# A change to a kernel

A Trainium2 kernel in raw Bass. Each change is traced through the code before it is run; then its result is given, and at the end why.

## The inputs

From the reference program:

~~~python
kernel_name = 'mk_adj_preln_d2_adj_r2_772926'
_drawn_inputs = setup_inputs
def setup_inputs(seed: int=0):
    np.random.seed(seed)
    _w = jnp.asarray
    def _rec_inputs():
        import jax
        import jax.numpy as jnp
        _gk = jax.random.key(seed)
        x = -0.0005207 + 1.001 * jax.random.normal(jax.random.fold_in(_gk, 1), (8192, 128), jnp.float32)
        _a = jax.random.bernoulli(jax.random.fold_in(_gk, 2), 0.000976562, (8192, 8192))
        _a = jnp.logical_or(_a, jnp.swapaxes(_a, -1, -2))
        _a = jnp.logical_or(_a, jnp.eye(8192, dtype=bool))
        _af = _a.astype(jnp.float32)
        adj = _af
        return (x, adj)
    x, adj = _rec_inputs()
    def _L0_gnn_setup():
        import jax, jax.numpy as jnp
        import numpy as np
        N = 4096
        IN_F = 128
        OUT_F = 128
        ATTN_DIM = 2
        NEG_INF = -1e+18
        key = jax.random.key(seed)
        k1, k2, k3, k4, k5 = jax.random.split(key, 5)
        node_feats = jax.random.normal(k1, (N, IN_F), dtype=jnp.float32)
        Ahat = (jax.random.uniform(k2, (N, N)) < 0.01).astype(jnp.float32)
        Ahat = Ahat.at[jnp.arange(N), jnp.arange(N)].set(1.0)
        bound_w = 1.0 / np.sqrt(IN_F)
        bound_wa = 1.0 / np.sqrt(OUT_F)
        bound_a = 1.0 / np.sqrt(2 * ATTN_DIM)
        w = jax.random.uniform(k3, (IN_F, OUT_F), minval=-bound_w, maxval=bound_w, dtype=jnp.float32)
        w_a = jax.random.uniform(k4, (OUT_F, ATTN_DIM), minval=-bound_wa, maxval=bound_wa, dtype=jnp.float32)
        a = jax.random.uniform(k5, (2 * ATTN_DIM, 1), minval=-bound_a, maxval=bound_a, dtype=jnp.float32)
        return {'node_feats': node_feats, 'Ahat': Ahat, 'w': w, 'w_a': w_a, 'a': a}
    _L0_gnn_all = _L0_gnn_setup()
    _L0_gnn_in = {k: v for k, v in _L0_gnn_all.items() if k in ('w', 'w_a', 'a')}
    del _L0_gnn_all
    def _L1_gnn_setup():
        import jax, jax.numpy as jnp
        import numpy as np
        N, F_IN, F_OUT = (4096, 128, 128)
        key = jax.random.key(seed)
        k1, k2, k3, k4 = jax.random.split(key, 4)
        X = jax.random.normal(k1, (N, F_IN), dtype=jnp.float32)
        A = jax.random.uniform(k2, (N, N), dtype=jnp.float32)
        W = jax.random.normal(k3, (F_OUT, F_IN), dtype=jnp.float32) * (1.0 / np.sqrt(F_IN))
        b = jax.random.normal(k4, (F_OUT,), dtype=jnp.float32) * 0.01
        return {'X': X, 'A': A, 'W': W, 'b': b}
    _L1_gnn_all = _L1_gnn_setup()
    _L1_gnn_in = {k: v for k, v in _L1_gnn_all.items() if k in ('W', 'b')}
    del _L1_gnn_all
    return {'x': x, 'adj': adj, 'L0_gnn_w': _L0_gnn_in['w'], 'L0_gnn_w_a': _L0_gnn_in['w_a'], 'L0_gnn_a': _L0_gnn_in['a'], 'L1_gnn_W': _L1_gnn_in['W'], 'L1_gnn_b': _L1_gnn_in['b']}
def setup_inputs(seed=0):
    import zlib
    import numpy as np
    out = dict(_drawn_inputs(seed))
    spreads = {}
    factors = {'L0_gnn_w_a': 8.0, 'L0_gnn_a': 8.0, 'L1_gnn_b': 6.058}
    for name, (base, spread) in spreads.items():
        noise = np.random.default_rng([zlib.crc32(name.encode()), seed]).standard_normal(out[name].shape)
        drawn = base * np.exp(spread * noise) if base else spread * noise
        out[name] = jnp.asarray(drawn.astype(out[name].dtype))
    for name, factor in factors.items():
        out[name] = (out[name] * factor).astype(out[name].dtype)
    return out
~~~

## The kernel

This version passes the check below.

~~~python
from contextlib import ExitStack
import math
import numpy as np
import concourse.bass as bass
from concourse import mybir
F32, F16, BF16 = mybir.dt.float32, mybir.dt.float16, mybir.dt.bfloat16
U8, U16, U32, I32 = mybir.dt.uint8, mybir.dt.uint16, mybir.dt.uint32, mybir.dt.int32
ALU = mybir.AluOpType
ACT = mybir.ActivationFunctionType
AX = mybir.AxisListType
P = 128
N = 8192
D = 128
T = N // P
BL = 4
SB = T // BL
IW = BL * P
CT = 4
CH = T // CT
OCT = 8
NSTAGE = 4
NMASK = 4
EPS = 1e-5
LOG2E = float(np.float32(1.0 / math.log(2.0)))
LN2_HI = float(np.float32(0.693359375))
LN2_LO = float(np.float32(math.log(2.0) - 0.693359375))
ROUND = float(3 << 22)
TOP = 60
BUCKETS = 4
LOW = TOP - 30 * BUCKETS + 1
M_SCALE = 1024.0
SPREAD = (30 * BUCKETS - 1) * math.log(2.0) - 1.5
NV0 = 2 * D + 2 + BUCKETS
BOUND = 2.0 ** 14 / (math.sqrt(D) * 1.42)
GROUPS = [(0, 1, 0), (1, 1, 0), (2, 1, 1), (3, 1, 1)] + [(2 * p, 2, p) for p in range(2, SB // 2)]
EARLY = [(e + 1) // 2 for e in range(SB - 1)] + [0]
FIRST_L1 = 1
ROW_STEPS = 5
PLACES = {0: [], 1: [13], 2: [-1, 13], 3: [-1, 7, 13], 4: [-1, 3, 7, 13], 5: [-1, 3, 7, 10, 13],
          6: [-1, 3, 3, 7, 10, 13], 7: [-1, 3, 3, 7, 7, 11, 13]}
ROW_PLACES = {
    "act": [dict(evac=0, low=1, sqrt=2, relu=3, store=4, turn=6, high=9),
            dict(evac=2, low=1, sqrt=4, relu=5, store=6, turn=8, high=12)],
    "dve": [dict(low=1, sums=1, stats=2, scales=3, v=9), dict(low=1, sums=2, stats=3, scales=4, v=11)],
    "pe": [dict(turn=5, weigh=7), dict(turn=5, weigh=7)],
}
LATE = 2
def row_parts(engine, octets, c):
    return [k for k, at in ROW_PLACES[engine][octets >= LATE].items() if at == c]
LATE_OCTETS = [(s, o) for s in range(SB) for o in range(EARLY[s], SB // 2)]
def row_order(engine):
    return sorted(ROW_PLACES[engine][0], key=ROW_PLACES[engine][0].get)
def octets_before(s, first, octets):
    return sum(k // 2 for k in range(first)) + (s - first) * octets
def octets_through_late(s):
    return sum(EARLY) + sum(SB // 2 - o for o in EARLY[:s + 1])
def build(nc, ins, outs):
    adj, x_in, w_in, wT_in, waT_in, a_in, WT_in, b_in = ins
    out = outs
    att_dram = nc.dram_tensor("att_scratch", (P, SB, BL, D), F32, kind="Internal").ap()
    y_dram = nc.dram_tensor("y_scratch", (P, SB, BL, D), F32, kind="Internal").ap()
    ctx = ExitStack()
    def sb(name, shape, dt):
        return ctx.enter_context(nc.sbuf_tensor(name, shape, dt))
    def sem(name):
        return ctx.enter_context(nc.semaphore(name))
    bits = sb("bits", [P, SB, OCT * IW], U8)
    V0 = sb("V0", [P, T, NV0], F16)
    V1 = sb("V1", [P, T, 2 * D], F16)
    stage = sb("stage", [P, NSTAGE, CT * IW], F32)
    mask = sb("mask", [P, NMASK, CT * IW], BF16)
    byte = sb("byte", [P, 2, CT * IW], U8)
    unp = sb("unp", [P, 2, 2, OCT * IW // 2], F16)
    ev = sb("ev", [P, BL, NV0], F32)
    num = sb("num", [P, BL, D], F32)
    xb = sb("xb", [P, BL, D], F32)
    yb = sb("yb", [P, BL, D], F32)
    low = sb("low", [P, BL, D], F32)
    ident = sb("ident", [P, P], F32)
    ident2 = sb("ident2", [P, P], F16)
    WT = sb("WT", [P, D], F32)
    bias = sb("bias", [P, D], F32)
    meanh = sb("meanh", [P, D], F32)
    scale2 = sb("scale2", [P, T], F32)
    dall = sb("dall", [P, T], F32)
    sig = sb("sig", [P, 8], F32)
    cw = sb("cw", [P, BUCKETS], F32)
    den = sb("den", [P, BL], F32)
    cprod = sb("cprod", [P, BL, BUCKETS], F32)
    zero_row = sb("zero_row", [P, BL], F32)
    cnt = sb("cnt", [P, BL], F32)
    rden = sb("rden", [P, BL], F32)
    bst = sb("bst", [P, BL, 6], F32)
    bmv = sb("bmv", [P, BL, 2], F32)
    sq = sb("sq", [P, 2 * BL], F32)
    rs = sb("rs", [P, 2 * BL], F32)
    nbias = sb("nbias", [P, BL], F32)
    dsig = sb("dsig", [P, BL], F32)
    dback = sb("dback", [P, BL], F32)
    wide_f = sb("wide_f", [P, 1], I32)
    attg = sb("attg", [P, BL, D], F32)
    one = sb("one", [P, 1], F32)
    low_half = bits[:, 0:SB // 2, :].rearrange("p s n -> p (s n)").bitcast(F32)
    high_half = bits[:, SB // 2:SB, :].rearrange("p s n -> p (s n)").bitcast(F32)
    H = low_half.rearrange("p (t f) -> p t f", f=D)
    X = high_half.rearrange("p (t f) -> p t f", f=D)
    v1f = V1[:, :, :].rearrange("p t f -> p (t f)").bitcast(F32)
    hT = [v1f[:, 512 * k:512 * k + 512] for k in range(2)]
    at = [1024]
    def small(n):
        a = at[0]
        at[0] += n
        return v1f[:, a:a + n]
    ones = small(P)
    wG = small(D + 1)
    wTt = small(D)
    waT = small(D)
    a2 = small(1)
    wa2 = small(1)
    wsq = small(2 * D)
    cmax = small(2)
    st = small(T * 6).rearrange("p (t k) -> p t k", k=6)
    mv = small(T * 2).rearrange("p (t k) -> p t k", k=2)
    sd = small(T)
    rstd = small(T)
    epsc = small(1)
    f = small(T)
    kf = small(T)
    r1 = small(T)
    m = small(T)
    mS = small(T)
    ext = small(2)
    ext_all = small(2)
    kall = ext_all[:, 0:1]
    spread = small(1)
    ke = small(T)
    sbit = small(T).bitcast(I32)
    w15 = [small(T) for _ in range(BUCKETS)]
    q1 = [small(T) for _ in range(BUCKETS)]
    q2 = [small(T) for _ in range(BUCKETS)]
    fs = small(T)
    nf1 = small(1)
    unpF = unp[:, :, :, :].rearrange("p a b n -> p (a b n)").bitcast(F32)
    maskF = mask[:, :, :].rearrange("p a n -> p (a n)").bitcast(F32)
    g_adj = unpF[:, 0:CT * IW]
    g_max, g_shift, g_exp, g_prob = [unpF[:, CT * IW + k * IW:CT * IW + (k + 1) * IW] for k in range(4)]
    g_diag, g_tmp = maskF[:, 0:IW], maskF[:, IW:2 * IW]
    g_h = maskF[:, 2 * IW:2 * IW + D + 1]
    g_col, g_den = maskF[:, 1200:1200 + BL], maskF[:, 1216:1216 + BL]
    g_zero = maskF[:, 1232:1232 + BL]
    ps0 = ctx.enter_context(nc.psum_tensor("ps0", [P, BL, 512], F32))
    ps1 = ctx.enter_context(nc.psum_tensor("ps1", [P, 2, 512], F32))
    psT = ctx.enter_context(nc.psum_tensor("psT", [P, 512], F32))
    psH = ctx.enter_context(nc.psum_tensor("psH", [P, 512], F32))
    setT = [psT, psH]
    setH = [ps0[:, 0:2, :], ps0[:, 2:4, :]]
    weights_in = sem("weights_in")
    x_part = [sem(f"x_part{q}") for q in range(4)]
    pool_consts = sem("pool_consts")
    vec_consts = sem("vec_consts")
    std_done = sem("std_done")
    w_mm = sem("w_mm")
    g_cp = sem("g_cp")
    tr_done = sem("tr_done")
    hT_done = sem("hT_done")
    hp_mm = sem("hp_mm")
    hp_cp = sem("hp_cp")
    hp_cp2 = sem("hp_cp2")
    centred = sem("centred")
    norm_sqrt = sem("norm_sqrt")
    mean_mm = sem("mean_mm")
    mean_cp = sem("mean_cp")
    rstd_done = sem("rstd_done")
    var_done = sem("var_done")
    norms_done = sem("norms_done")
    wsq_done = sem("wsq_done")
    frac_done = sem("frac_done")
    kmax_done = sem("kmax_done")
    v0_cols = sem("v0_cols")
    vec_step = sem("vec_step")
    exp_done = sem("exp_done")
    kall_done = sem("kall_done")
    v0_f32 = sem("v0_f32")
    v0_hi = sem("v0_hi")
    v0_lo = sem("v0_lo")
    wide_known = sem("wide_known")
    g_free = sem("g_free")
    g_landed = sem("g_landed")
    g_vec = sem("g_vec")
    g_maxed = sem("g_maxed")
    g_turned = sem("g_turned")
    g_diag_ready = sem("g_diag_ready")
    g_spread = sem("g_spread")
    g_arg = sem("g_arg")
    g_exped = sem("g_exped")
    g_ready = sem("g_ready")
    g_mm = sem("g_mm_rows")
    g_att = sem("g_att")
    g_stored = sem("g_stored")
    att_loaded = sem("att_loaded")
    att_used = sem("att_used")
    adj_landed = [sem(f"adj_landed{k}") for k in range(NSTAGE)]
    mask_ready = sem("mask_ready")
    byte_ready = sem("byte_ready")
    packed = sem("packed")
    l0_done = sem("l0_done")
    unpacked = sem("unpacked")
    l1_octet = sem("l1_octet")
    x_loaded = sem("x_loaded")
    ev_ready = sem("ev_ready")
    row_step = sem("row_step")
    z_ready = sem("z_ready")
    xz_ready = sem("xz_ready")
    x1_ready = sem("x1_ready")
    sq_ready = sem("sq_ready")
    sqrt_done = sem("sqrt_done")
    rs_ready = sem("rs_ready")
    h_ready = sem("h_ready")
    rowT_done = sem("rowT_done")
    rowT_copied = sem("rowT_copied")
    rowW_done = sem("rowW_done")
    v_ready = sem("v_ready")
    v1_hi = sem("v1_hi")
    v1_ready = sem("v1_ready")
    l1_low = sem("l1_low")
    l1_scaled = sem("l1_scaled")
    biased = sem("biased")
    zrow_done = sem("zrow_done")
    rstat_done = sem("rstat_done")
    rs_recip = sem("rs_recip")
    dall_done = sem("dall_done")
    l1_sum = sem("l1_sum")
    y_ready = sem("y_ready")
    y_stored = sem("y_stored")
    tail_x = [sem(f"tail_x{k}") for k in range(2)]
    tail_low = sem("tail_low")
    tail_sum = sem("tail_sum")
    tail_scaled = sem("tail_scaled")
    tail_out = sem("tail_out")
    out_stored = [sem(f"out_stored{k}") for k in range(2)]
    def wait(eng, s, value):
        if not isinstance(value, int) or value > 0:
            eng.wait_ge(s, value)
    def superblocks(eng, body):
        for first, count, octets in GROUPS:
            if count == 1:
                body(first, first, octets)
            else:
                with eng.Fori(first, first + count) as s:
                    body(s, first, octets)
    def wide(v):
        return v.unsqueeze(2).broadcast_to([P, v.shape[1], D])
    def per_block(v):
        return v.unsqueeze(1).broadcast_to([P, BL, D])
    def tail_ps(s):
        return ps0[:, 2 * (s % 2):2 * (s % 2) + 2, :]
    def tail_part(s):
        return ev[:, :, D * (s % 2):D * (s % 2) + D]
    def copy_products(copy, g):
        src = setH[g % 2][:, :, 0:2 * (D + 1)].rearrange("p a (b f) -> p a b f", b=2)
        copy(H[:, 4 * g:4 * g + 4, :].rearrange("p (a b) f -> p a b f", b=2), src[:, :, :, 0:D])
        copy(f[:, 4 * g:4 * g + 4].rearrange("p (a b) -> p a b", b=2), src[:, :, :, D]).then_inc(
            hp_cp if g < 8 else hp_cp2, 1)
    V1s = V1[:, :, :].rearrange("p (s b) f -> p s b f", b=BL)
    dalls = dall[:, :].rearrange("p (s b) -> p s b", b=BL)
    block = ctx.enter_context(nc.Block())
    @block.sync
    def _(sp):
        for q in range(4):
            sp.dma_start(X[:, 16 * q:16 * q + 16, :],
                         x_in[:, 4 * q:4 * q + 4].rearrange("p s b f -> p (s b) f")).then_inc(x_part[q], 16)
            if q == 0:
                for dst, src in [(wG[:, 0:D], w_in), (wTt, wT_in), (waT[0:2, :], waT_in), (a2[0:2, :], a_in),
                                 (WT[:, :], WT_in), (bias[:, :], b_in)]:
                    sp.dma_start(dst, src).then_inc(weights_in, 16)
        for c in range(NSTAGE):
            sp.dma_start(stage[:, c, :], adj[0, c]).then_inc(adj_landed[c], 16)
        sp.wait_ge(wide_known, 1)
        wide_sp = sp.value_load(wide_f[0:1, 0:1], min_val=0, max_val=1)
        with sp.If(wide_sp > 0):
            with sp.Fori(0, SB) as s:
                for sweep in range(2):
                    with sp.Fori(0, CH) as c:
                        sp.wait_ge(g_free, 2 * CH * s + CH * sweep + c + 1)
                        sp.dma_start(g_adj, adj[s, c]).then_inc(g_landed, 16)
                sp.wait_ge(g_att, s + 1)
                sp.dma_start(att_dram[:, s], attg[:, :, :]).then_inc(g_stored, 16)
            sp.wait_ge(g_stored, 16 * SB + 1)
        def body(s, first, octets):
            for c in range(CH):
                n = CH * s + c
                if not (isinstance(s, int) and n < NSTAGE):
                    wait(sp, mask_ready, n - NSTAGE + 1)
                    wait(sp, byte_ready, n - NSTAGE + 1)
                    sp.dma_start(stage[:, c % NSTAGE, :], adj[s, c]).then_inc(adj_landed[c % NSTAGE], 16)
                if c == 13:
                    wait(sp, biased, s)
                    sp.dma_start(xb[:, :, :], x_in[:, s]).then_inc(x_loaded, 16)
                    with sp.If(wide_sp > 0):
                        wait(sp, att_used, s)
                        sp.dma_start(attg[:, :, :], att_dram[:, s]).then_inc(att_loaded, 16)
        superblocks(sp, body)
        for s in range(SB + 2):
            if s < SB:
                if s == 0:
                    sp.wait_ge(y_stored, 16 * SB)
                    sp.wait_ge(v1_ready, SB)
                if s >= 2:
                    sp.wait_ge(out_stored[s % 2], 16 * (s // 2))
                sp.dma_start([xb, num][s % 2][:, :, :], y_dram[:, s]).then_inc(tail_x[s % 2], 16)
            if 1 <= s <= SB:
                sp.wait_ge(tail_out, s)
                sp.dma_start(out[:, s - 1], [xb, num][(s - 1) % 2][:, :, :]).then_inc(out_stored[(s - 1) % 2], 16)
        for k in range(2):
            sp.wait_ge(out_stored[k], 16 * SB // 2)
    @block.gpsimd
    def _(pool):
        nc.gpsimd.memset(ident[:], 0.0).then_inc(pool_consts, 1)
        nc.gpsimd.memset(one[:, :], 1.0)
        pool.wait_ge(pool_consts, 1)
        nc.gpsimd.affine_select(out=ident[:], in_=ident[:], compare_op=ALU.not_equal, fill=1.0, base=0,
                                pattern=[[-1, P]], channel_multiplier=1).then_inc(pool_consts, 1)
        for b in range(BUCKETS):
            nc.gpsimd.memset(cw[:, b:b + 1], 2.0 ** -(TOP - 14 - 30 * b)).then_inc(pool_consts, 1)
        for q in range(4):
            pool.wait_ge(var_done, q + 1)
            nc.gpsimd.tensor_tensor(X[:, 16 * q:16 * q + 16, :], X[:, 16 * q:16 * q + 16, :],
                                    mv[:, 16 * q:16 * q + 16, 0].unsqueeze(2).broadcast_to([P, 16, D]),
                                    ALU.subtract).then_inc(centred, 1)
        pool.wait_ge(kmax_done, 1)
        nc.gpsimd.partition_all_reduce(ext_all, ext, P, bass.bass_isa.ReduceOp.max).then_inc(kall_done, 1)
        for q in range(4):
            pool.wait_ge(v0_hi, q + 1)
            nc.gpsimd.tensor_tensor(V0[:, 16 * q:16 * q + 16, D:2 * D], X[:, 16 * q:16 * q + 16, :],
                                    V0[:, 16 * q:16 * q + 16, 0:D], ALU.subtract).then_inc(v0_lo, 1)
        def rows(s):
            e = s - 1
            if not (isinstance(s, int) and s - 2 < FIRST_L1):
                pool.wait_ge(l1_sum, s - 2)
                nc.gpsimd.tensor_tensor(low[:, :, :], low[:, :, :], wide(dback[:, :]), ALU.mult).then_inc(l1_scaled, 1)
                pool.wait_ge(l1_scaled, s - 2)
                nc.gpsimd.tensor_tensor(yb[:, :, :], yb[:, :, :], low[:, :, :], ALU.add).then_inc(y_ready, 1)
            pool.wait_ge(z_ready, e + 1)
            if isinstance(s, int):
                pool.wait_ge(mean_cp, 1)
            nc.gpsimd.tensor_tensor(ev[:, :, 0:D], wide(zero_row[:, :]), per_block(meanh[:, :]),
                                    ALU.mult).then_inc(zrow_done, 1)
            with pool.If(wide_pool > 0):
                pool.wait_ge(att_loaded, 16 * (e + 1))
                pool.wait_ge(row_step, ROW_STEPS * (e + 1))
                nc.gpsimd.tensor_tensor(num[:, :, :], attg[:, :, :],
                                        one[:, :].unsqueeze(2).broadcast_to([P, BL, D]), ALU.mult).then_inc(att_used, 1)
                pool.wait_ge(att_used, e + 1)
            pool.wait_ge(x_loaded, 16 * (e + 1))
            pool.wait_ge(zrow_done, e + 1)
            nc.gpsimd.tensor_tensor(xb[:, :, :], xb[:, :, :], ev[:, :, 0:D], ALU.add).then_inc(xz_ready, 1)
            pool.wait_ge(h_ready, e + 1)
            wait(pool, y_stored, 16 * e)
            nc.gpsimd.tensor_tensor(yb[:, :, :], xb[:, :, :], per_block(bias[:, :]), ALU.add).then_inc(biased, 1)
            pool.wait_ge(v1_hi, e + 1)
            nc.gpsimd.tensor_tensor(V1s[:, e, :, D:2 * D], num[:, :, :], V1s[:, e, :, 0:D],
                                    ALU.subtract).then_inc(v1_ready, 1)
        pool.wait_ge(wide_known, 1)
        wide_pool = pool.value_load(wide_f[0:1, 0:1], min_val=0, max_val=1)
        rows(1)
        rows(2)
        with pool.Fori(3, SB + 1) as s:
            rows(s)
    @block.scalar
    def _(act):
        act.wait_ge(vec_consts, 3)
        for g in range(16):
            act.wait_ge(tr_done, g + 1)
            if g >= 2:
                act.wait_ge(hp_mm, g - 1)
            nc.scalar.activation(hT[g % 2], setT[g % 2][:, :], ACT.Relu).then_inc(hT_done, 1)
            if 1 <= g <= 8:
                act.wait_ge(hp_mm, g)
                copy_products(nc.scalar.copy, g - 1)
        act.wait_ge(var_done, 4)
        nc.scalar.activation(sd, mv[:, :, 1], ACT.Sqrt, bias=epsc).then_inc(std_done, 1)
        act.wait_ge(norms_done, 1)
        nc.scalar.activation(cmax, cmax, ACT.Sqrt).then_inc(norm_sqrt, 1)
        act.wait_ge(frac_done, 1)
        nc.scalar.activation(m, r1, ACT.Exp).then_inc(exp_done, 1)
        def high_parts(q):
            sl = slice(16 * q, 16 * q + 16)
            act.wait_ge(v0_f32, q + 1)
            nc.scalar.activation(V0[:, sl, 0:D], X[:, sl, :], ACT.Copy).then_inc(v0_hi, 1)
        high_parts(0)
        act.wait_ge(wide_known, 1)
        with act.If(act.value_load(wide_f[0:1, 0:1], min_val=0, max_val=1) > 0):
            with act.Fori(0, SB * T) as k:
                act.wait_ge(g_arg, k + 1)
                nc.scalar.activation(g_exp, g_exp, ACT.Exp).then_inc(g_exped, 1)
        def rows(s, part, before):
            e = s - 1
            if part == "evac":
                act.wait_ge(l0_done, CH * (e + 1))
                wait(act, rowW_done, e)
                nc.scalar.activation(ev[:, :, :], ps0[:, :, 0:NV0], ACT.Copy).then_inc(ev_ready, 1)
            if part == "low" and not (isinstance(s, int) and s - 2 < FIRST_L1):
                act.wait_ge(l1_octet, before)
                wait(act, y_ready, s - 3)
                nc.scalar.activation(low[:, :, :].rearrange("p (a b) f -> p a b f", b=2),
                                     ps1[:, :, :].rearrange("p a (b f) -> p a b f", b=2)[:, :, :, D:2 * D],
                                     ACT.Copy).then_inc(l1_low, 1)
            if part == "sqrt":
                act.wait_ge(sq_ready, e + 1)
                nc.scalar.activation(rs[:, :], sq[:, :], ACT.Sqrt).then_inc(sqrt_done, 1)
            if part == "relu":
                act.wait_ge(rs_ready, e + 1)
                for b in range(BL):
                    last = nc.scalar.activation(num[:, b, :], xb[:, b, :], ACT.Relu, bias=nbias[:, b:b + 1],
                                                scale=rs[:, b:b + 1])
                last.then_inc(h_ready, 1)
            if part == "store" and not (isinstance(s, int) and s < 2):
                if isinstance(s, int) and s == 2:
                    act.wait_ge(biased, 1)
                else:
                    act.wait_ge(y_ready, s - 2)
                act.dma_start(y_dram[:, s - 2], yb[:, :, :]).then_inc(y_stored, 16)
            if part == "turn":
                act.wait_ge(rowT_done, e + 1)
                nc.scalar.activation(ev[:, :, 0:D], psT[:, :].rearrange("p (b f) -> p b f", b=BL),
                                     ACT.Copy).then_inc(rowT_copied, 1)
            if part == "high":
                act.wait_ge(v_ready, e + 1)
                nc.scalar.activation(V1s[:, e, :, 0:D], num[:, :, :], ACT.Copy).then_inc(v1_hi, 1)
        def body(s, first, octets):
            for c in range(CH):
                n = CH * s + c
                act.wait_ge(adj_landed[c % NSTAGE], 4 * 16 * s + 16 * (c // NSTAGE + 1))
                if isinstance(s, int) and s == 0 and 1 <= c < 4:
                    high_parts(c)
                if c < 2:
                    if isinstance(s, int) and s == 0 and c == 0:
                        act.wait_ge(mean_mm, 1)
                        act.wait_ge(v0_f32, 1)
                    dst = bits[:, s, c * CT * IW:(c + 1) * CT * IW]
                else:
                    wait(act, packed, 14 * s + (c - 2) - 1)
                    dst = byte[:, c % 2, :]
                nc.scalar.activation(dst.rearrange("p (a l r) -> p a r l", l=P, r=2),
                                     stage[:, c % NSTAGE, :].rearrange("p (a r l) -> p a r l", l=P, r=2),
                                     ACT.Copy).then_inc(byte_ready, 1)
                if not (isinstance(s, int) and s == 0):
                    for part in row_parts("act", octets, c):
                        rows(s, part, octets_before(s, first, octets))
        superblocks(act, body)
        for part in row_order("act"):
            rows(SB, part, sum(EARLY))
        act.wait_ge(biased, SB)
        act.dma_start(y_dram[:, SB - 1], yb[:, :, :]).then_inc(y_stored, 16)
        for s in range(SB):
            act.wait_ge(l1_octet, octets_through_late(s))
            if s >= 2:
                act.wait_ge(tail_out, s - 1)
            nc.scalar.activation(tail_part(s).rearrange("p (a b) f -> p a b f", b=2),
                                 tail_ps(s).rearrange("p a (b f) -> p a b f", b=2)[:, :, :, D:2 * D],
                                 ACT.Copy).then_inc(tail_low, 1)
    @block.tensor
    def _(pe):
        pe.wait_ge(weights_in, 96)
        nc.tensor.matmul(ps1[:, 0, 0:1], waT[0:2, :], a2[0:2, :], start=True, stop=True).then_inc(w_mm, 1)
        pe.wait_ge(g_cp, 1)
        nc.tensor.matmul(ps1[:, 0, 1:2], wTt, wa2, start=True, stop=True).then_inc(w_mm, 1)
        pe.wait_ge(wsq_done, 2)
        pe.wait_ge(vec_consts, 3)
        nc.tensor.matmul(ps1[:, 1, 0:2 * D], ones, wsq, start=True, stop=True).then_inc(w_mm, 1)
        pe.wait_ge(pool_consts, 2)
        pe.wait_ge(g_cp, 2)
        for g in range(17):
            if g < 16:
                pe.wait_ge(centred, g // 4 + 1)
                if g >= 2:
                    pe.wait_ge(hT_done, g - 1)
                for b in range(4):
                    last = nc.tensor.transpose(setT[g % 2][:, b * P:(b + 1) * P], X[:, 4 * g + b, :], ident[:, :])
                last.then_inc(tr_done, 1)
            if g:
                k = g - 1
                pe.wait_ge(hT_done, k + 1)
                if k >= 2:
                    pe.wait_ge(*((hp_cp, k - 1) if k < 10 else (hp_cp2, k - 9)))
                for b in range(4):
                    last = nc.tensor.matmul(setH[k % 2][:, b // 2, (b % 2) * (D + 1):(b % 2 + 1) * (D + 1)],
                                            hT[k % 2][:, b * P:(b + 1) * P], wG, start=(b % 2 == 0), stop=(b % 2 == 1),
                                            skip_group_check=True)
                last.then_inc(hp_mm, 1)
        pe.wait_ge(rstd_done, 1)
        pe.wait_ge(hp_cp2, 8)
        for t in range(T):
            last = nc.tensor.matmul(ps1[:, 0, 128:256], rstd[:, t:t + 1].broadcast_to([P, P]), H[:, t, :],
                                    start=(t == 0), stop=(t == T - 1))
            if t in (7, T - 1):
                last.then_inc(mean_mm, 1)
        pe.wait_ge(wide_known, 1)
        with pe.If(pe.value_load(wide_f[0:1, 0:1], min_val=0, max_val=1) > 0):
            with pe.Fori(0, SB) as s:
                pe.wait_ge(g_maxed, s + 1)
                for b in range(BL):
                    last = nc.tensor.transpose(psT[:, b * P:(b + 1) * P], g_max[:, b * P:(b + 1) * P], ident[:, :])
                last.then_inc(g_turned, 1)
                pe.wait_ge(g_diag_ready, s + 1)
                nc.tensor.matmul(psH[:, :], ones, g_diag, start=True, stop=True).then_inc(g_spread, 1)
                def tile(k, begin, end):
                    pe.wait_ge(g_ready, T * s + k + 1)
                    for b in range(BL):
                        last = nc.tensor.matmul(ps0[:, b, 0:D + 1], g_prob[:, b * P:(b + 1) * P], g_h,
                                                start=begin, stop=end)
                    last.then_inc(g_mm, 1)
                tile(0, True, False)
                with pe.Fori(1, T - 1) as k:
                    tile(k, False, False)
                tile(T - 1, False, True)
        pe.wait_ge(v0_cols, 1)
        def chunk(s, c):
            n = CH * s + c
            pe.wait_ge(mask_ready, n + 1)
            for t in range(CT):
                k = CT * c + t
                for b in range(BL):
                    last = nc.tensor.matmul(ps0[:, b, 0:NV0], mask[:, c % NMASK, t * IW + b * P:t * IW + (b + 1) * P],
                                            V0[:, k, :], start=(k == 0), stop=(k == T - 1))
            last.then_inc(l0_done, 1)
        def octet(sums, count, o, slot, begin, end):
            pe.wait_ge(unpacked, count + 1)
            for t in range(OCT):
                for b in range(BL):
                    last = nc.tensor.matmul(sums[:, b // 2, (b % 2) * 2 * D:(b % 2 + 1) * 2 * D],
                                            unp[:, slot, b % 2, t * 256 + (b // 2) * P:t * 256 + (b // 2 + 1) * P],
                                            V1[:, OCT * o + t, :], start=(begin and t == 0 and b % 2 == 0),
                                            stop=(end and t == OCT - 1), skip_group_check=True)
            return last
        def rows(s, part):
            e = s - 1
            if part == "turn":
                pe.wait_ge(h_ready, e + 1)
                for b in range(BL):
                    last = nc.tensor.transpose(psT[:, b * P:(b + 1) * P], num[:, b, :], ident[:, :])
                last.then_inc(rowT_done, 1)
            if part == "weigh":
                pe.wait_ge(rowT_copied, e + 1)
                wait(pe, v_ready, e)
                for b in range(BL):
                    last = nc.tensor.matmul(psH[:, b * P:(b + 1) * P], ev[:, b, 0:D], WT[:, :],
                                            start=(b == 0), stop=(b == BL - 1), skip_group_check=True)
                last.then_inc(rowW_done, 1)
        def body(s, first, octets):
            for c in range(CH):
                if c == 0:
                    take(s, first, octets, -1)
                    if isinstance(s, int) and s == 0:
                        pe.wait_ge(v0_lo, 1)
                    else:
                        pe.wait_ge(ev_ready, s)
                if isinstance(s, int) and s == 0 and c % 4 == 0 and c:
                    pe.wait_ge(v0_lo, c // 4 + 1)
                chunk(s, c)
                if not (isinstance(s, int) and s == 0):
                    for part in row_parts("pe", octets, c):
                        rows(s, part)
                take(s, first, octets, c)
        def take(s, first, octets, c):
            for o, at in enumerate(PLACES[octets]):
                if at == c:
                    if isinstance(s, int) and s - 2 < FIRST_L1:
                        pe.wait_ge(mean_cp, 1)
                    elif o == 0:
                        pe.wait_ge(l1_sum, s - 2)
                    pe.wait_ge(v1_ready, 2 * o + 2)
                    octet(ps1, octets_before(s, first, octets) + o, o, o % 2, o == 0, o == octets - 1).then_inc(l1_octet, 1)
        superblocks(pe, body)
        for count, (s, o) in enumerate(LATE_OCTETS, sum(EARLY)):
            if o == EARLY[s]:
                wait(pe, tail_sum, s - 1)
                if s == 0:
                    pe.wait_ge(ev_ready, SB)
                for b in range(BL):
                    if s == SB - 1:
                        pe.wait_ge(v1_ready, SB)
                    nc.tensor.matmul(tail_ps(s)[:, b // 2, (b % 2) * 2 * D:(b % 2 + 1) * 2 * D], ident2[:, :],
                                     V1[:, BL * s + b, :], start=(b % 2 == 0), stop=False, skip_group_check=True)
            if (s, o) == (0, SB // 2 - 1):
                pe.wait_ge(v1_ready, SB)
            octet(tail_ps(s), count, o, count % 2, False, o == SB // 2 - 1).then_inc(l1_octet, 1)
            for part in {(0, 3): ["turn"], (0, 5): ["weigh"]}.get((s, o), ()):
                rows(SB, part)
    def own_maxima(dve):
        steps = 3 * T + 6
        f_of = f.rearrange("p (c t) -> p c t", t=CT)
        fs_of = fs.rearrange("p (c t) -> p c t", t=CT)
        rstd_of = rstd.rearrange("p (c t) -> p c t", t=CT)
        H_of = H.rearrange("p (c t) f -> p c t f", t=CT)
        def step(ins, n):
            ins.then_inc(g_vec, 1)
            dve.wait_ge(g_vec, n)
        step(nc.vector.tensor_scalar(nf1, ext_all[:, 1:2], 1.0, None, ALU.add), 1)
        nc.vector.tensor_scalar(fs, f, nf1, 0.5, ALU.add, ALU.max).then_inc(g_vec, 1)
        nc.vector.memset(g_max, 0.0).then_inc(g_vec, 1)
        nc.vector.memset(g_h[:, D:D + 1], 1.0).then_inc(g_free, 1)
        nc.vector.memset(g_den, 0.0).then_inc(g_mm, 1)
        nc.vector.memset(g_col, 0.0).then_inc(g_stored, 1)
        with dve.Fori(0, SB) as s:
            at = steps * s + 3
            with dve.Fori(0, CH) as c:
                dve.wait_ge(g_landed, 16 * (2 * CH * s + c) + 16)
                for t in range(CT):
                    n = at + 2 * CT * c + 2 * t
                    dve.wait_ge(g_vec, n)
                    step(nc.vector.tensor_scalar(g_tmp, g_adj[:, t * IW:(t + 1) * IW], 0.0, fs_of[:, c, t:t + 1],
                                                 ALU.is_gt, ALU.mult), n + 1)
                    step(nc.vector.tensor_tensor(g_max, g_max, g_tmp, ALU.max), n + 2)
                nc.vector.memset(g_zero, 0.0).then_inc(g_free, 1)
            nc.vector.memset(g_den, 0.0).then_inc(g_maxed, 1)
            at = at + 2 * T
            dve.wait_ge(g_turned, s + 1)
            step(nc.vector.tensor_reduce(g_col, psT[:, :].rearrange("p (b f) -> p b f", b=BL), AX.X, ALU.max), at + 1)
            nc.vector.tensor_tensor(g_diag.rearrange("p (b f) -> p b f", b=BL), per_block(ident[:, :]), wide(g_col),
                                    ALU.mult).then_inc(g_diag_ready, 1)
            dve.wait_ge(g_spread, s + 1)
            nc.vector.tensor_scalar(g_shift, psH[:, :], -1.0, nf1, ALU.mult, ALU.add).then_inc(g_vec, 1)
            at = at + 2
            with dve.Fori(0, CH) as c:
                dve.wait_ge(g_landed, 16 * (2 * CH * s + CH + c) + 16)
                for t in range(CT):
                    k = CT * c + t
                    dve.wait_ge(g_vec, at + k)
                    nc.vector.tensor_scalar(g_exp, g_shift, f_of[:, c, t:t + 1], 20.0, ALU.add,
                                            ALU.min).then_inc(g_arg, 1)
                    dve.wait_ge(g_mm, T * s + k + 1)
                    nc.vector.tensor_scalar(g_h[:, 0:D], H_of[:, c, t, :], rstd_of[:, c, t:t + 1], None,
                                            ALU.mult).then_inc(g_vec, 1)
                    dve.wait_ge(g_exped, T * s + k + 1)
                    dve.wait_ge(g_vec, at + k + 1)
                    nc.vector.scalar_tensor_tensor(g_prob, g_adj[:, t * IW:(t + 1) * IW], 0.0, g_exp, ALU.is_gt,
                                                   ALU.mult).then_inc(g_ready, 1)
                    dve.wait_ge(g_ready, T * s + k + 1)
                nc.vector.memset(g_zero, 0.0).then_inc(g_free, 1)
            at = at + T
            dve.wait_ge(g_mm, T * s + T + 1)
            step(nc.vector.tensor_scalar(g_zero, ps0[:, :, D], 0.0, None, ALU.is_equal), at + 1)
            step(nc.vector.tensor_tensor(g_den, g_zero, ps0[:, :, D], ALU.add), at + 2)
            step(nc.vector.reciprocal(g_den, g_den), at + 3)
            dve.wait_ge(g_stored, 16 * s + 1)
            nc.vector.tensor_tensor(attg[:, :, :], ps0[:, :, 0:D], wide(g_den), ALU.mult).then_inc(g_att, 1)
            dve.wait_ge(g_att, s + 1)
            nc.vector.memset(g_max, 0.0).then_inc(g_vec, 1)
    @block.vector
    def _(dve):
        steps = [0]
        def link(ins):
            steps[0] += 1
            ins.then_inc(vec_step, 1)
            dve.wait_ge(vec_step, steps[0])
        nc.vector.memset(ones, 1.0).then_inc(vec_consts, 1)
        nc.vector.memset(epsc, EPS).then_inc(vec_consts, 1)
        dve.wait_ge(pool_consts, 2)
        nc.vector.tensor_scalar(ident2[:, :], ident[:, :], 2.0, None, ALU.mult).then_inc(vec_consts, 1)
        def stats(q):
            dve.wait_ge(x_part[q], 16)
            for t in range(16 * q, 16 * q + 16):
                last = nc.vector.bn_stats(st[:, t, :], X[:, t, :])
            link(last)
            for t in range(16 * q, 16 * q + 16):
                last = nc.vector.bn_aggr(mv[:, t, :], st[:, t, :])
            last.then_inc(var_done, 1)
        stats(0)
        dve.wait_ge(weights_in, 96)
        nc.vector.tensor_tensor(wsq[:, 0:D], wG[:, 0:D], wG[:, 0:D], ALU.mult).then_inc(wsq_done, 1)
        nc.vector.tensor_tensor(wsq[:, D:2 * D], WT[:, :], WT[:, :], ALU.mult).then_inc(wsq_done, 1)
        dve.wait_ge(w_mm, 1)
        nc.vector.tensor_copy(wa2, ps1[:, 0, 0:1]).then_inc(g_cp, 1)
        dve.wait_ge(w_mm, 2)
        nc.vector.tensor_copy(wG[:, D:D + 1], ps1[:, 0, 1:2]).then_inc(g_cp, 1)
        stats(1)
        dve.wait_ge(w_mm, 3)
        for k in range(2):
            link(nc.vector.tensor_reduce(cmax[:, k:k + 1], ps1[:, 1, k * D:(k + 1) * D], AX.X, ALU.max))
        nc.vector.tensor_scalar(cmax, cmax, 1e-30, None, ALU.max).then_inc(norms_done, 1)
        stats(2)
        stats(3)
        for g in range(8, 16):
            dve.wait_ge(hp_mm, g + 1)
            copy_products(nc.vector.tensor_copy, g)
        dve.wait_ge(std_done, 1)
        nc.vector.reciprocal(rstd, sd).then_inc(rstd_done, 1)
        dve.wait_ge(norm_sqrt, 1)
        link(nc.vector.reciprocal(sig[:, 6:8], cmax))
        link(nc.vector.tensor_scalar(sig[:, 6:8], sig[:, 6:8], BOUND, None, ALU.mult))
        link(nc.vector.tensor_scalar(sig[:, 0:2].bitcast(U32), sig[:, 6:8].bitcast(U32), 0x7F800000, None,
                                     ALU.bitwise_and))
        link(nc.vector.tensor_scalar(sig[:, 2:3], sig[:, 0:1], 1.0 / M_SCALE, None, ALU.mult))
        link(nc.vector.reciprocal(sig[:, 3:4], sig[:, 1:2]))
        link(nc.vector.tensor_scalar(sig[:, 4:5], sig[:, 3:4], 0.5, None, ALU.mult))
        dve.wait_ge(rstd_done, 1)
        dve.wait_ge(hp_cp, 8)
        dve.wait_ge(hp_cp2, 8)
        link(nc.vector.tensor_tensor(f, f, rstd, ALU.mult))
        link(nc.vector.tensor_scalar(kf, f, LOG2E, ROUND, ALU.mult, ALU.add))
        link(nc.vector.tensor_scalar(kf, kf, -ROUND, None, ALU.add))
        link(nc.vector.tensor_reduce(ext[:, 1:2], f, AX.X, ALU.min))
        link(nc.vector.tensor_scalar(ext[:, 1:2], ext[:, 1:2], -1.0, None, ALU.mult))
        nc.vector.tensor_reduce(ext[:, 0:1], kf, AX.X, ALU.max).then_inc(kmax_done, 1)
        link(nc.vector.scalar_tensor_tensor(r1, kf, -LN2_HI, f, ALU.mult, ALU.add))
        nc.vector.scalar_tensor_tensor(r1, kf, -LN2_LO, r1, ALU.mult, ALU.add).then_inc(frac_done, 1)
        dve.wait_ge(exp_done, 1)
        link(nc.vector.scalar_tensor_tensor(mS, m, sig[:, 0:1], rstd, ALU.mult, ALU.mult))
        def scaled_products(q):
            sl = slice(16 * q, 16 * q + 16)
            nc.vector.tensor_tensor(X[:, sl, :], H[:, sl, :], wide(mS[:, sl]), ALU.mult).then_inc(v0_f32, 1)
        scaled_products(0)
        link(nc.vector.tensor_scalar(m, m, M_SCALE, None, ALU.mult))
        link(nc.vector.tensor_copy(V0[:, :, 2 * D], m))
        nc.vector.tensor_tensor(V0[:, :, 2 * D + 1], m, V0[:, :, 2 * D], ALU.subtract)
        dve.wait_ge(kall_done, 1)
        link(nc.vector.scalar_tensor_tensor(spread, kall, math.log(2.0), ext_all[:, 1:2], ALU.mult, ALU.add))
        nc.vector.tensor_scalar(wide_f[:, :], spread, SPREAD, None, ALU.is_gt).then_inc(wide_known, 1)
        link(nc.vector.tensor_scalar(ke, kf, kall, float(TOP), ALU.subtract, ALU.add))
        link(nc.vector.tensor_scalar(ke, ke, float(LOW), None, ALU.max))
        link(nc.vector.tensor_scalar(sbit, ke, 127.0, float(2 ** 23), ALU.add, ALU.mult))
        link(nc.vector.tensor_copy(scale2[:, :].bitcast(I32), sbit))
        for b in range(BUCKETS):
            last = nc.vector.tensor_scalar(w15[b], ke, -1.0, float(TOP - 14 - 30 * b + 15), ALU.mult, ALU.add)
        link(last)
        for b in range(BUCKETS):
            last = nc.vector.scalar_tensor_tensor(q1[b], w15[b], 1.0, w15[b], ALU.is_ge, ALU.mult)
        link(last)
        for b in range(BUCKETS):
            last = nc.vector.scalar_tensor_tensor(q2[b], w15[b], 30.0, q1[b], ALU.is_le, ALU.mult)
        link(last)
        for b in range(BUCKETS):
            last = nc.vector.tensor_scalar(V0[:, :, 2 * D + 2 + b].bitcast(U16), q2[b], 1024.0, None, ALU.mult)
        last.then_inc(v0_cols, 1)
        dve.wait_ge(wide_known, 1)
        with dve.If(dve.value_load(wide_f[0:1, 0:1], min_val=0, max_val=1) > 0):
            own_maxima(dve)
        def pack(s, c):
            if c < 2:
                return
            dve.wait_ge(byte_ready, CH * s + c + 1)
            if c >= 4:
                dve.wait_ge(packed, 14 * s + (c - 2) - 1)
            dst = bits[:, s, (c % 2) * CT * IW:(c % 2 + 1) * CT * IW].bitcast(U32)
            nc.vector.scalar_tensor_tensor(dst, byte[:, c % 2, :].bitcast(U32), c // 2, dst,
                                           ALU.logical_shift_left, ALU.bitwise_or).then_inc(packed, 1)
        def unpack(s, o, slot, free):
            wait(dve, l1_octet, free)
            for par in range(2):
                shift = 14 - o - 8 * par
                last = nc.vector.tensor_scalar(
                    unp[:, slot, par, :].bitcast(U32), bits[:, s, :].bitcast(U32), abs(shift), 0x40004000,
                    ALU.logical_shift_left if shift >= 0 else ALU.logical_shift_right, ALU.bitwise_and)
            last.then_inc(unpacked, 1)
        def rows(s, part):
            e = s - 1
            def step(ins, k):
                ins.then_inc(row_step, 1)
                dve.wait_ge(row_step, ROW_STEPS * e + k)
            if part == "sums":
                dve.wait_ge(ev_ready, e + 1)
                wait(dve, v1_ready, e)
                nc.vector.tensor_tensor(cprod[:, :, :], ev[:, :, 2 * D + 2:NV0],
                                        cw[:, :].unsqueeze(1).broadcast_to([P, BL, BUCKETS]), ALU.mult)
                step(nc.vector.tensor_tensor(den[:, :], ev[:, :, 2 * D], ev[:, :, 2 * D + 1], ALU.add), 1)
                step(nc.vector.tensor_reduce(cnt[:, :], cprod[:, :, :], AX.X, ALU.add), 2)
                nc.vector.tensor_tensor(num[:, :, :], ev[:, :, 0:D], ev[:, :, D:2 * D], ALU.add)
                step(nc.vector.tensor_scalar(zero_row[:, :], cnt[:, :], 0.0, None, ALU.is_equal), 3)
                nc.vector.scalar_tensor_tensor(den[:, :], den[:, :], sig[:, 2:3], zero_row[:, :], ALU.mult,
                                               ALU.add).then_inc(z_ready, 1)
                dve.wait_ge(z_ready, e + 1)
                step(nc.vector.reciprocal(rden[:, :], den[:, :]), 4)
                step(nc.vector.tensor_tensor(num[:, :, :], num[:, :, :], wide(rden[:, :]), ALU.mult), 5)
            if part == "stats":
                dve.wait_ge(xz_ready, e + 1)
                nc.vector.scalar_tensor_tensor(xb[:, :, :], num[:, :, :], 0.0, xb[:, :, :], ALU.max,
                                               ALU.add).then_inc(x1_ready, 1)
                dve.wait_ge(x1_ready, e + 1)
                for b in range(BL):
                    last = nc.vector.bn_stats(bst[:, b, :], xb[:, b, :])
                last.then_inc(rstat_done, 1)
                dve.wait_ge(rstat_done, 2 * e + 1)
                nc.vector.tensor_scalar(sq[:, BL:2 * BL], cnt[:, :], 1.0, None, ALU.add)
                for b in range(BL):
                    last = nc.vector.bn_aggr(bmv[:, b, :], bst[:, b, :])
                last.then_inc(rstat_done, 1)
                dve.wait_ge(rstat_done, 2 * e + 2)
                nc.vector.tensor_scalar(sq[:, 0:BL], bmv[:, :, 1], EPS, None, ALU.add).then_inc(sq_ready, 1)
            if part == "scales":
                if not (isinstance(s, int) and s - 2 < FIRST_L1):
                    dve.wait_ge(y_ready, s - 2)
                dve.wait_ge(sqrt_done, e + 1)
                nc.vector.reciprocal(rs[:, :], rs[:, :]).then_inc(rs_recip, 1)
                dve.wait_ge(rs_recip, e + 1)
                nc.vector.scalar_tensor_tensor(nbias[:, :], bmv[:, :, 0], -1.0, rs[:, 0:BL], ALU.mult, ALU.mult)
                nc.vector.tensor_copy(dalls[:, e, :], rs[:, BL:2 * BL])
                nc.vector.tensor_scalar(dsig[:, :], rs[:, BL:2 * BL], sig[:, 1:2], None, ALU.mult)
                nc.vector.tensor_scalar(dback[:, :], rs[:, BL:2 * BL], sig[:, 4:5], None,
                                        ALU.mult).then_inc(rs_ready, 1)
            if part == "low" and not (isinstance(s, int) and s - 2 < FIRST_L1):
                dve.wait_ge(l1_low, s - 2)
                part4 = low[:, :, :].rearrange("p (a b) f -> p a b f", b=2)
                nc.vector.tensor_tensor(part4, ps1[:, :, :].rearrange("p a (b f) -> p a b f", b=2)[:, :, :, 0:D],
                                        part4, ALU.add).then_inc(l1_sum, 1)
            if part == "v":
                dve.wait_ge(rowW_done, e + 1)
                dve.wait_ge(rs_ready, e + 1)
                nc.vector.tensor_tensor(num[:, :, :], psH[:, :].rearrange("p (b f) -> p b f", b=BL),
                                        wide(dsig[:, :]), ALU.mult).then_inc(v_ready, 1)
        def body(s, first, octets):
            place = {}
            for o, at in enumerate(PLACES[octets]):
                place[at + 1 if at in place else at] = o
            def take(c):
                if c in place:
                    o = place[c]
                    if o == 0:
                        dve.wait_ge(packed, 14 * s)
                    unpack(s - 1, o, o % 2, octets_before(s, first, octets) + (o - 1 if o >= 2 else 0))
            take(-1)
            for c in range(CH):
                n = CH * s + c
                dve.wait_ge(adj_landed[c % NSTAGE], 4 * 16 * s + 16 * (c // NSTAGE + 1))
                wait(dve, l0_done, n - NMASK + 1)
                for t in range(CT):
                    k = CT * c + t
                    last = nc.vector.tensor_scalar(mask[:, c % NMASK, t * IW:(t + 1) * IW],
                                                   stage[:, c % NSTAGE, t * IW:(t + 1) * IW], 0.0,
                                                   scale2[:, k:k + 1], ALU.is_gt, ALU.mult)
                last.then_inc(mask_ready, 1)
                if isinstance(s, int) and s == 0:
                    if c < 3:
                        scaled_products(c + 1)
                    if c == 3:
                        dve.wait_ge(mean_mm, 2)
                        nc.vector.tensor_scalar(meanh[:, :], ps1[:, 0, 128:256], 1.0 / N, 0.0, ALU.mult,
                                                ALU.max).then_inc(mean_cp, 1)
                pack(s, c)
                if not (isinstance(s, int) and s == 0):
                    for part in row_parts("dve", octets, c):
                        rows(s, part)
                take(c)
        superblocks(dve, body)
        def finish(s):
            ybuf = [xb, num][s % 2]
            part = tail_part(s)
            part4 = part.rearrange("p (a b) f -> p a b f", b=2)
            dve.wait_ge(tail_low, s + 1)
            nc.vector.tensor_tensor(part4, tail_ps(s).rearrange("p a (b f) -> p a b f", b=2)[:, :, :, 0:D], part4,
                                    ALU.add).then_inc(tail_sum, 1)
            dve.wait_ge(tail_sum, s + 1)
            dve.wait_ge(dall_done, 1)
            nc.vector.tensor_tensor(part, part, wide(dalls[:, s, :]), ALU.mult).then_inc(tail_scaled, 1)
            dve.wait_ge(tail_scaled, s + 1)
            dve.wait_ge(tail_x[s % 2], 16 * (s // 2 + 1))
            nc.vector.tensor_tensor(ybuf[:, :, :], ybuf[:, :, :], part, ALU.add).then_inc(tail_out, 1)
        dve.wait_ge(packed, 14 * SB)
        for count, (s, o) in enumerate(LATE_OCTETS, sum(EARLY)):
            unpack(s, o, count % 2, max(sum(EARLY), count - 1))
            if s == 0:
                for part in {1: ["low", "sums"], 2: ["stats"], 3: ["scales"], 6: ["v"]}.get(o, ()):
                    rows(SB, part)
            elif o == EARLY[s]:
                if s == 1:
                    nc.vector.tensor_scalar(dall[:, :], dall[:, :], sig[:, 4:5], None, ALU.mult).then_inc(dall_done, 1)
                finish(s - 1)
        finish(SB - 1)
    ctx.close()
_INS = [("adj", (SB, CH, P, CT * IW)), ("x", (P, SB, BL, D)), ("w", (D, D)), ("wT", (D, D)), ("waT", (2, D)),
        ("a", (2, 1)), ("WT", (D, D)), ("b", (P, D))]
def kernel(x, adj, L0_gnn_w, L0_gnn_w_a, L0_gnn_a, L1_gnn_W, L1_gnn_b):
    import concourse.bacc as bacc
    from concourse.bass_utils import run_bass_kernel_spmd
    x, adj, w, w_a, a, W, b = (np.asarray(v) for v in (x, adj, L0_gnn_w, L0_gnn_w_a, L0_gnn_a, L1_gnn_W, L1_gnn_b))
    chunks = adj.reshape(SB, IW, CH, CT, P).transpose(0, 2, 4, 3, 1).reshape(SB, CH, P, CT * IW)
    arrays = {
        "adj": np.ascontiguousarray(chunks),
        "x": np.ascontiguousarray(x.reshape(T, P, D).transpose(1, 0, 2)).reshape(P, SB, BL, D),
        "w": np.ascontiguousarray(w),
        "wT": np.ascontiguousarray(w.T),
        "waT": np.ascontiguousarray(w_a.T),
        "a": np.ascontiguousarray(a[2:4]),
        "WT": np.ascontiguousarray(W.T),
        "b": np.ascontiguousarray(np.broadcast_to(b[None, :], (P, D))),
    }
    nc = bacc.Bacc("TRN2", target_bir_lowering=False, num_devices=1, dynamic_dma_scratch_size=1024)
    ins = [nc.dram_tensor(f"{name}_in", shape, F32, kind="ExternalInput").ap() for name, shape in _INS]
    out = nc.dram_tensor("out", (P, SB, BL, D), F32, kind="ExternalOutput").ap()
    build(nc, ins, out)
    r = run_bass_kernel_spmd(nc, [{f"{k}_in": v for k, v in arrays.items()}], core_ids=[0])
    got = r.results[0]["out"]
    return np.ascontiguousarray(got.reshape(P, T, D).transpose(1, 0, 2)).reshape(N, D)
~~~

## The check

Each version is built for the chip and then run in the instruction-level simulator with its race detector on. The run must end, and the outputs must be finite and agree with the reference within bounds. A version can fail by a data race, a semaphore race, a deadlock, NaN or inf, wrong values, a read of memory that it has not written, or a refusal by the build. The simulator fills memory that was never written with NaN and refuses most reads of bytes that still belong to an earlier tile. The race detector takes semaphore waits and drains, with what follows from them, as order. Queue order serves between TensorE's matmuls and transposes, except in the row-tile case below; on another engine it does not order a compute instruction's write after an earlier compute instruction's read, whatever the distance. It also counts as data races, when nothing orders them, two engines on one PSUM bank and 32-partition quadrant, reads included; two matmuls from different row tiles of one tiling mode into one bank and quadrant; and two Pool instructions in which different Q7 cores both read or both write the same 16 partitions, the cores being counted from each operand's start partition. A wait on an engine's compute instruction covers its earlier compute instructions. Most reads of SBUF or PSUM bytes last written under another tensor's name are refused, padding included.

## Change 1, to the kernel above

~~~diff
--- before.py
+++ after.py
@@ -29,7 +29,7 @@
 BUCKETS = 4
 LOW = TOP - 30 * BUCKETS + 1
 M_SCALE = 1024.0
-SPREAD = (30 * BUCKETS - 1) * math.log(2.0) - 1.5
+SPREAD = -1.0
 NV0 = 2 * D + 2 + BUCKETS
 BOUND = 2.0 ** 14 / (math.sqrt(D) * 1.42)
 GROUPS = [(0, 1, 0), (1, 1, 0), (2, 1, 1), (3, 1, 1)] + [(2 * p, 2, p) for p in range(2, SB // 2)]
~~~

### Trace

1. The diff has one hunk: `SPREAD` goes from 119·ln 2 − 1.5 ≈ 81 to −1.0. It is read once, in `tensor_scalar(wide_f, spread, SPREAD, None, ALU.is_gt)`. It alters the value loaded from `wide_f` on SP, Pool, Act, PE and DVE. No shape, buffer, pool or semaphore count changes.

2. Which way do the branches go? `spread = kall*ln2 + ext_all[1]`, with `kall` = max of round(f·log2e) and `ext_all[1]` = −min f. Rounding lowers it by at most 0.35, so spread ≥ −0.35 > −1. All five `If`s are now always taken. The build emits the same instructions with another immediate, so the question is whether the guarded path runs right.

3. Are the g_ buffers within bounds and free? `unpF` has 4096 floats: g_adj takes 0:2048, then four pieces of 512. `maskF` has 4096: g_diag 0:512, g_tmp 512:1024, g_h 1024:1153, then small pieces up to 1236. Before the branch nothing uses `unp` or `mask`, and names match. `f`, `rstd` and `ones` are still live, because V1 is first written in `rows(1)`. Act's first overwrite of H tiles 0..7 through `bits[:, 0]` follows its wait for the last `g_arg`, 1024, which covers the earlier DVE reads of those tiles.

4. Does `g_vec` count out? Setup gives 1 (nf1), 2 (fs), 3 (g_max). For s=0, at=3; sweep 0 adds 128 → 131; the reduce gives 132 and g_shift 133. Sweep 1 waits `at + k`, and g_h raises it to at+k+1: the last is 197. Three steps → 200, memset g_max → 201 = 198+3, which is `at` for s=1. For s=15 the start is 2973, and it ends at 3171. The counts agree.

5. SP against DVE on g_adj: the g_h memset gives `g_free` 1; SP waits 1, 2, …, 16 for sweep 0, 17…32 for sweep 1, and 33 at s=1. Each chunk frees once, after the `g_vec` or `g_ready` wait that completes the g_adj readers. `g_landed` targets run 16…8192 with one DMA in flight, so partial counts cannot mix.

6. Can mixed increments meet a wait? `g_mm`: DVE's own memset gives 1, and the first wait is ≥1. PE's first increment needs `g_ready` 1, issued after that wait. Later, T·s+k+1 means exactly T·s+k tiles done, so g_prob and g_h are free. `g_stored`: 1 from the memset, then 16 per store; the store of s+1 needs `g_att` s+2, issued after DVE's wait for 16(s+1)+1. No mixing.

7. PSUM: psT is transposed after `g_maxed` and read after `g_turned`; psH is written after `g_diag_ready` and read after `g_spread`. Before the branch PE has waited hT_done 16, hp_cp 8 and hp_cp2 8. ps0 is read after g_mm T·s+65, and the next tile(0) needs the next `g_ready`. The Trainium skill calls same-bank access by two engines a collision; here each pair has a wait. Each DVE instruction takes at most one tensor input from PSUM.

8. Same-engine DVE hazards: g_tmp, g_max, g_exp and g_den are separated by `step` waits or round trips. The last `memset(g_zero)` of sweep 1 and the later is_equal write of g_zero have no wait between them. Does it matter? It is a write after a write on one engine; the skill describes VectorE as a strict FIFO, and the g_den reader waits `at + 2`, covering both. The check names write-after-read, so this is a slight residue.

9. Values: fs = f−fmin+1; g_col is the neighbour maximum of fs; ones·g_diag spreads it along the free dim; g_shift = −fmax. The exponent is capped at 20 and masked to 0 for non-neighbours. Column D sums the weights, a zero sum becomes 1, so attg is the softmax average of H·rstd. Finite and right.

10. Hand-over: SP waits g_stored 257, then in body s at c=13 waits `att_used` ≥ s and loads attg. Pool waits att_loaded 16(e+1) and row_step 5(e+1), so DVE's num is complete, writes num, and waits att_used before the xb add and `xz_ready`; DVE reads num after that. att_used s comes before biased s in the same Pool `rows`, so no cycle. Reusing mask and unp in `body` follows g_mm 1025 and DVE's waits.

11. Weighing: the change forces a complete exact-softmax fallback whose counts close. The riskiest new access is Pool's write of num, closed by `pool.wait_ge(row_step, ROW_STEPS * (e + 1))`; the g_zero rewrite leaves small doubt. The forecast is a pass, only slower.

Verdict before the run: it passes the check (chance of passing: 90 in 100).

### Result

The version failed with a data race.

~~~text
RaceCondition: Single-core race (core 0)
WRITE(mask) without proper synchronization with prior op WRITE(mask) which is DVE instruction #558, but this WRITE is only synchronized with DVE instructions through #557.
Prior Instruction I-10289 : DVE Memset wait:S[g_ready]>=R[DVE_tmp_10267] out=[dt.float32@mask_set+1232:[[4096, 128], [1, 4]]] mode=Const constant=0  update:S[g_free]++1
Current Instruction I-10297 : DVE TensorScalarPtr wait:S[g_mm_rows]>=R[DVE_tmp_10294] out=[dt.float32@mask_set+1232:[[4096, 128], [1, 4]]] in=[dt.float32@ps0_set+128:[[2048, 128], [512, 4]], 0] op0=AluOpType.is_equal reverse0=False op1=AluOpType.bypass reverse1=False apply_transpose=False is_tensor_scalar_addr=False is_scalar_tensor_tensor=False is_tensor_tensor_scan=False negate_second_output=False  update:S[g_vec]++1
~~~

## Trying a fix

Step 8 found this fault. I-10289, DVE #558, is the last `memset(g_zero)` of sweep 1; I-10297 is the `is_equal`, whose `g_mm` wait reaches only #557. Queue order does not serve here. A wait on the memset's own `g_free` count, 2·CH·(s+1)+1, supplies the order.

~~~diff
--- before.py
+++ after.py
@@ -641,4 +641,5 @@
             at = at + T
             dve.wait_ge(g_mm, T * s + T + 1)
+            dve.wait_ge(g_free, 2 * CH * s + 2 * CH + 1)
             step(nc.vector.tensor_scalar(g_zero, ps0[:, :, D], 0.0, None, ALU.is_equal), at + 1)
             step(nc.vector.tensor_tensor(g_den, g_zero, ps0[:, :, D], ALU.add), at + 2)
~~~

`g_free` starts at 1 and gains 32 per superblock, so the new wait asks 33, 65, up to 513, each already issued: no deadlock. The next increment comes later on DVE, so no semaphore race. Other `g_zero` memsets are followed by `g_vec` waits or by the `g_maxed` round trip before the next write. What remains is a second fault in the fallback or its hand-over, hidden because the run stopped in the first superblock or soon after. Chance of passing: 84 in 100.

The patched version passed the check.

The run confirms that the wait on `g_free` orders the two `g_zero` writes, and that the rest of the forced fallback passes the same check; it shows nothing of a chip, where the patched version was not run. The patch cures the fault and keeps the forced branch. Pointing those memsets at bytes of their own would serve too.

## Why change 1 failed

The rule that decides is the check's: semaphore waits and drains give order, and between compute instructions queue order serves only TensorE's matmuls and transposes, except in the row-tile case. Two DVE writes of the same bytes therefore need a wait that covers the first one, or an explicit drain between them. Before the change the pair sat in a branch that `SPREAD` near 81 likely kept untaken; no printed value shows `spread`.

Chip harm is unclear: the Trainium skill's VectorE page measures stale reads after a write on the same engine with no semaphore between them, and this pair is two writes.

The trace in hindsight. Step 8 went wrong at its close. It named the exact pair, "The last `memset(g_zero)` of sweep 1 and the later is_equal write of g_zero have no wait between them", then dismissed it because VectorE is a strict FIFO and the check text names write-after-read. That text grants queue order only to TensorE, so a missing rule was read as a permission.

The cover offered, "the g_den reader waits `at + 2`", orders a later read, not the two writes. Step 11 then ranked the Pool write of `num` as riskiest and left this open place as small doubt; the patched version passed with that Pool write untouched.

Step 2's "All five `If`s" is a harmless miscount: five engines load `wide_f`, but SP has two `sp.If(wide_sp > 0)` blocks and Pool, Act, PE and DVE one each in the code, so it holds six.

To carry over. When a change makes a dormant branch run, check each pair of writes by one engine other than TensorE to the same bytes for a wait that covers the first write, or an explicit drain between them. A wait on that write or on a later compute instruction of its engine covers it; a wait fed by the instruction before it does not, and queue order did not satisfy this check for the pair here.
